# Rebalancing the q/k/v depthwise-convolution and norm phase across engines, with extra idle matmuls to keep TensorE warm

A Trainium2 kernel in raw Bass, reviewed for correctness before it was run.

## The reference

~~~python
import numpy as np
import jax
import jax.numpy as jnp
def _softmax(x, axis=-1):
    return jax.nn.softmax(x, axis=axis)
def _gelu(x):
    return jax.nn.gelu(x, approximate=True)
def _silu(x):
    return jax.nn.silu(x)
def _sigmoid(x):
    return jax.nn.sigmoid(x)
def _layernorm(x, axis=-1, eps=1e-05):
    m = jnp.mean(x, axis=axis, keepdims=True)
    v = jnp.var(x, axis=axis, keepdims=True)
    return (x - m) / jnp.sqrt(v + eps)
def _scatter_add(tgt, idx, src, axis=0):
    return tgt.at[idx].add(src)
def _segment_sum(src, seg, n):
    return jax.ops.segment_sum(src, seg, n)
kernel_name = 'mk_metaformer_d1_conv_nchw384_r4_fc019b'
def setup_inputs(seed: int=0):
    np.random.seed(seed)
    _w = jnp.asarray
    def _rec_inputs():
        import jax
        import jax.numpy as jnp
        _gk = jax.random.key(seed)
        x = -0.0003483 + 1 * jax.random.normal(jax.random.fold_in(_gk, 1), (1, 96, 48, 48), jnp.float32)
        return x
    x = _rec_inputs()
    def _L0_conv_setup():
        import jax, jax.numpy as jnp
        import numpy as np
        from jax import lax
        DIM = 96
        HEADS = 8
        DS = 2
        def _topk_softmax(attn, kk):
            idx = lax.top_k(attn, kk)[1]
            mask = jax.nn.one_hot(idx, attn.shape[-1], dtype=attn.dtype).sum(-2)
            return jax.nn.softmax(jnp.where(mask > 0, attn, -jnp.inf), axis=-1)
        key = jax.random.key(seed)
        ks = jax.random.split(key, 6)
        d = DIM
        x = jax.random.normal(ks[0], (1, d, 48, 48), jnp.float32)
        w_qkv = jax.random.normal(ks[1], (3 * d, d), jnp.float32) * 0.02
        b_qkv = jnp.zeros((3 * d,), jnp.float32)
        w_dw = jax.random.normal(ks[2], (3 * d, 1, 3, 3), jnp.float32) * 0.1
        b_dw = jnp.zeros((3 * d,), jnp.float32)
        w_proj = jax.random.normal(ks[3], (d, d), jnp.float32) * 0.02
        b_proj = jnp.zeros((d,), jnp.float32)
        temperature = jnp.ones((HEADS, 1, 1), jnp.float32)
        a1 = jnp.array([0.2], jnp.float32)
        a2 = jnp.array([0.2], jnp.float32)
        a3 = jnp.array([0.2], jnp.float32)
        a4 = jnp.array([0.2], jnp.float32)
        return {'x': x, 'w_qkv': w_qkv, 'b_qkv': b_qkv, 'w_dw': w_dw, 'b_dw': b_dw, 'w_proj': w_proj, 'b_proj': b_proj, 'temperature': temperature, 'a1': a1, 'a2': a2, 'a3': a3, 'a4': a4}
    _L0_conv_all = _L0_conv_setup()
    _L0_conv_in = {k: v for k, v in _L0_conv_all.items() if k in ('w_qkv', 'b_qkv', 'w_dw', 'b_dw', 'w_proj', 'b_proj', 'temperature', 'a1', 'a2', 'a3', 'a4')}
    del _L0_conv_all
    def _L0_ffn_setup():
        import jax, jax.numpy as jnp
        import numpy as np
        NUM_EXPERTS = 4
        TOP_K = 2
        DIM = 96
        HID = 4 * DIM
        key = jax.random.key(seed)
        ks = jax.random.split(key, 5)
        B, S = (16, 512)
        scale_in = 1.0 / np.sqrt(DIM)
        scale_hid = 1.0 / np.sqrt(HID)
        return {'x': jax.random.normal(ks[0], (B, S, DIM), dtype=jnp.float32), 'gate_w': jax.random.normal(ks[1], (DIM, NUM_EXPERTS), dtype=jnp.float32) * scale_in, 'gate_b': jnp.zeros((NUM_EXPERTS,), dtype=jnp.float32), 'w1': jax.random.normal(ks[2], (NUM_EXPERTS, DIM, HID), dtype=jnp.float32) * scale_in, 'b1': jnp.zeros((NUM_EXPERTS, HID), dtype=jnp.float32), 'w2': jax.random.normal(ks[3], (NUM_EXPERTS, HID, DIM), dtype=jnp.float32) * scale_hid, 'b2': jnp.zeros((NUM_EXPERTS, DIM), dtype=jnp.float32)}
    _L0_ffn_all = _L0_ffn_setup()
    _L0_ffn_in = {k: v for k, v in _L0_ffn_all.items() if k in ('gate_w', 'gate_b', 'w1', 'b1', 'w2', 'b2')}
    del _L0_ffn_all
    return {'x': x, 'L0_conv_w_qkv': _L0_conv_in['w_qkv'], 'L0_conv_b_qkv': _L0_conv_in['b_qkv'], 'L0_conv_w_dw': _L0_conv_in['w_dw'], 'L0_conv_b_dw': _L0_conv_in['b_dw'], 'L0_conv_w_proj': _L0_conv_in['w_proj'], 'L0_conv_b_proj': _L0_conv_in['b_proj'], 'L0_conv_temperature': _L0_conv_in['temperature'], 'L0_conv_a1': _L0_conv_in['a1'], 'L0_conv_a2': _L0_conv_in['a2'], 'L0_conv_a3': _L0_conv_in['a3'], 'L0_conv_a4': _L0_conv_in['a4'], 'L0_ffn_gate_w': _L0_ffn_in['gate_w'], 'L0_ffn_gate_b': _L0_ffn_in['gate_b'], 'L0_ffn_w1': _L0_ffn_in['w1'], 'L0_ffn_b1': _L0_ffn_in['b1'], 'L0_ffn_w2': _L0_ffn_in['w2'], 'L0_ffn_b2': _L0_ffn_in['b2']}
def reference(x, L0_conv_w_qkv, L0_conv_b_qkv, L0_conv_w_dw, L0_conv_b_dw, L0_conv_w_proj, L0_conv_b_proj, L0_conv_temperature, L0_conv_a1, L0_conv_a2, L0_conv_a3, L0_conv_a4, L0_ffn_gate_w, L0_ffn_gate_b, L0_ffn_w1, L0_ffn_b1, L0_ffn_w2, L0_ffn_b2):
    import jax
    import jax.numpy as jnp
    def _L0_conv_ref(x, w_qkv, b_qkv, w_dw, b_dw, w_proj, b_proj, temperature, a1, a2, a3, a4):
        import jax, jax.numpy as jnp
        import numpy as np
        from jax import lax
        DIM = 96
        HEADS = 8
        DS = 2
        def _topk_softmax(attn, kk):
            idx = lax.top_k(attn, kk)[1]
            mask = jax.nn.one_hot(idx, attn.shape[-1], dtype=attn.dtype).sum(-2)
            return jax.nn.softmax(jnp.where(mask > 0, attn, -jnp.inf), axis=-1)
        b, c, h, w = x.shape
        qkv = jnp.einsum('bchw,oc->bohw', x, w_qkv) + b_qkv[None, :, None, None]
        hs, ws = (h // DS, w // DS)
        qkv = qkv.reshape(b, 3 * c, hs, DS, ws, DS).max(axis=(3, 5))
        qkv = lax.conv_general_dilated(qkv, w_dw, (1, 1), 'SAME', feature_group_count=3 * c, dimension_numbers=('NCHW', 'OIHW', 'NCHW'))
        qkv = qkv + b_dw[None, :, None, None]
        q, k, v = jnp.split(qkv, 3, axis=1)
        hw = hs * ws
        C = c // HEADS
        q = q.reshape(b, HEADS, C, hw)
        k = k.reshape(b, HEADS, C, hw)
        v = v.reshape(b, HEADS, C, hw)
        q = q / jnp.clip(jnp.linalg.norm(q, axis=-1, keepdims=True), 1e-12)
        k = k / jnp.clip(jnp.linalg.norm(k, axis=-1, keepdims=True), 1e-12)
        attn = jnp.einsum('bhcn,bhdn->bhcd', q, k) * temperature[None]
        out = _topk_softmax(attn, C // 2) @ v * a1 + _topk_softmax(attn, C * 2 // 3) @ v * a2 + _topk_softmax(attn, C * 3 // 4) @ v * a3 + _topk_softmax(attn, C * 4 // 5) @ v * a4
        out = out.reshape(b, c, hs, ws)
        out = jax.nn.gelu(out, approximate=False)
        out = jnp.repeat(jnp.repeat(out, DS, axis=2), DS, axis=3)
        out = jnp.einsum('bchw,oc->bohw', out, w_proj) + b_proj[None, :, None, None]
        return out
    def _L0_ffn_ref(x, gate_w, gate_b, w1, b1, w2, b2):
        import jax, jax.numpy as jnp
        import numpy as np
        NUM_EXPERTS = 4
        TOP_K = 2
        DIM = 96
        HID = 4 * DIM
        scores = jnp.einsum('bsd,de->bse', x, gate_w) + gate_b
        probs = jax.nn.softmax(scores, axis=-1)
        topk_vals, topk_idx = jax.lax.top_k(probs, TOP_K)
        mask = jnp.sum(jax.nn.one_hot(topk_idx, NUM_EXPERTS, dtype=probs.dtype), axis=-2)
        masked = probs * mask
        masked = masked / (jnp.sum(masked, axis=-1, keepdims=True) + 1e-09)
        h = jax.nn.gelu(jnp.einsum('bsd,edh->ebsh', x, w1) + b1[:, None, None, :], approximate=False)
        y = jnp.einsum('ebsh,ehd->ebsd', h, w2) + b2[:, None, None, :]
        out = jnp.einsum('bse,ebsd->bsd', masked, y)
        return out
    def _gn(v, G=32, eps=1e-05):
        B_, C_, H_, W_ = v.shape
        g = v.reshape(B_, G, C_ // G, H_, W_)
        m = jnp.mean(g, axis=(2, 3, 4), keepdims=True)
        s = jnp.var(g, axis=(2, 3, 4), keepdims=True)
        return ((g - m) / jnp.sqrt(s + eps)).reshape(v.shape)
    def _ln_c(v, eps=1e-06):
        m = jnp.mean(v, axis=1, keepdims=True)
        s = jnp.var(v, axis=1, keepdims=True)
        return (v - m) / jnp.sqrt(s + eps)
    def _ln_t(v, eps=1e-05):
        m = jnp.mean(v, axis=-1, keepdims=True)
        s = jnp.var(v, axis=-1, keepdims=True)
        return (v - m) / jnp.sqrt(s + eps)
    def _to_tokens(v):
        B_, C_, H_, W_ = v.shape
        return v.reshape(B_, C_, H_ * W_).transpose(0, 2, 1)
    def _from_tokens(t, like):
        B_, C_, H_, W_ = like.shape
        return t.transpose(0, 2, 1).reshape(B_, C_, H_, W_)
    x = x + _L0_conv_ref(_ln_c(x), L0_conv_w_qkv, L0_conv_b_qkv, L0_conv_w_dw, L0_conv_b_dw, L0_conv_w_proj, L0_conv_b_proj, L0_conv_temperature, L0_conv_a1, L0_conv_a2, L0_conv_a3, L0_conv_a4)
    t = _to_tokens(x)
    t = t + _L0_ffn_ref(_ln_t(t), L0_ffn_gate_w, L0_ffn_gate_b, L0_ffn_w1, L0_ffn_b1, L0_ffn_w2, L0_ffn_b2)
    x = _from_tokens(t, x)
    return x
_drawn_inputs = setup_inputs
def setup_inputs(seed=0):
    import zlib
    import numpy as np
    out = dict(_drawn_inputs(seed))
    spreads = {'L0_conv_b_qkv': (0.0, 0.8),
     'L0_conv_b_dw': (0.0, 0.8),
     'L0_conv_b_proj': (0.0, 0.1),
     'L0_conv_temperature': (1.0, 0.6),
     'L0_ffn_gate_b': (0.0, 0.1),
     'L0_ffn_b1': (0.0, 0.1),
     'L0_ffn_b2': (0.0, 0.1)}
    factors = {'L0_conv_w_qkv': 8.0, 'L0_conv_w_dw': 8.0, 'L0_conv_w_proj': 5.446}
    for name, (base, spread) in spreads.items():
        noise = np.random.default_rng([zlib.crc32(name.encode()), seed]).standard_normal(out[name].shape)
        drawn = base * np.exp(spread * noise) if base else spread * noise
        out[name] = jnp.asarray(drawn.astype(out[name].dtype))
    for name, factor in factors.items():
        out[name] = (out[name] * factor).astype(out[name].dtype)
    return out
~~~

## The kernel before

This version passed the check below.

Parts that the change does not touch are left out, as marked.

~~~python
import concourse.bass as bass
from concourse import mybir
from contextlib import ExitStack
F32 = mybir.dt.float32
F32R = mybir.dt.float32r
BF16 = mybir.dt.bfloat16
I32 = mybir.dt.int32
ALU = mybir.AluOpType
ACT = mybir.ActivationFunctionType
AX = mybir.AxisListType
C = 96
IMG = 48
TOK = IMG * IMG
POOL = IMG // 2
PIX = POOL * POOL
PAD = POOL + 2
HEADS = 8
DH = C // HEADS
KEEP = (DH // 2, DH * 2 // 3, DH * 3 // 4, DH * 4 // 5)
E = 4
HID = 4 * C
HT = HID // 128
NH = E * HT
CH = 384
NCH = TOK // CH
TPC = CH // 128
NT = TOK // 128
HALF = NCH // 2
NPAIR = NH // 2
LAG = 2
IDLE = {"start": 24, "before scores": 1, "softmax": 1}
IDLE_TURN = (0, 3, 3, 0, 0, 0)
BY_SCALAR = (1, 4, 5)
XT_PARTS = (0, 3, 9, 18)
XP = 5
XW = C + E
GO_PARTS = ((0, 0, 3), (0, 3, 9), (1, 9, 18))
BY_VECTOR_2 = (0, 1, 2, 3, 4, 5, 6, 7, 13, 14, 15, 16, 17)
BY_SCALAR_2 = (8, 9, 10, 11, 12)
SCALAR_TILES = {1: (8, 9), 2: (10, 11, 12)}
TURNS_IN_FIRST = ((), (), (1,), (2,), (3,), (4,))
WHOLE = {0: (0, 1, 2, 3, 4, 5), 1: (0, 1, 2), NCH - 1: (4, 5)}
HIGH_BY_SCALAR = ((), (), (0, 2, 4))
KEPT = 4
TURN_GATES_AT = 0
SECOND_CHUNK = {1: ((0, 0), (0, 1)), 2: ((0, 2), (0, 3)), 3: ((1, 0),), 4: ((1, 1),)}
HB = 3
BANK = 512
TB = PIX // C
HP = PIX // 2
P_QKV = 0
P_PROJ = P_QKV + 3 * C
P_GATE = P_PROJ + C
P_DW = P_GATE + E
P_SPLIT = P_DW + 27
P_BDW = P_SPLIT
P_PW = P_BDW + 3
P_BPROJ = P_PW + C
P_TEMP = P_BPROJ + 1
P_A = P_TEMP + 1
P_B2 = P_A + 4
P_END = P_B2 + E
K_ID = 0
K_BLK = K_ID + 128
K_TRI = K_BLK + C
K_CEN = K_TRI + DH * DH
K_END = K_CEN + XW
QKV_ORDER = ((1, 0), (1, 1), (1, 2), (0, 0), (0, 1), (1, 3), (1, 4), (1, 5), (0, 2), (0, 3), (0, 4), (0, 5),
             (2, 0), (2, 1), (2, 2), (2, 3), (2, 4), (2, 5))
SECOND_HALF_TURNS = {(1, 3): (3, 4), (1, 4): (5,)}
POOL_ORDER = ((1, 0), (0, 0), (1, 1), (1, 2), (0, 1), (0, 2), (2, 0), (2, 1), (2, 2))
PAIR_BANK = {(1, 0): 0, (1, 1): 2, (0, 0): 6, (1, 2): 0, (0, 1): 2, (0, 2): 6, (2, 0): 0, (2, 1): 2, (2, 2): 6}
POOLED_BEFORE = {(1, 2): (1, 0), (0, 1): (1, 1), (0, 2): (0, 0), (2, 0): (1, 2), (2, 1): (0, 1), (2, 2): (0, 2)}
LOWS_AFTER_POOL = {(0, 0): (3, 4), (1, 1): (5,)}
K_POOLED = 1 + POOL_ORDER.index((1, 2))
Q_POOLED = 1 + POOL_ORDER.index((0, 2))
V_POOLED = len(POOL_ORDER)
Q_TAPS = 4
KNORM_AT = 7
def finished(q):
    return tuple(e for e in range(E) if (HT * e + HT - 1) // 2 == q)
def gated_now(c, p):
    if is_chunk(c, 0):
        return ()
    if is_chunk(c, 1):
        return SECOND_CHUNK.get(p, ())
    if p < LAG:
        return tuple((c - 1, e) for e in finished(p - LAG + NPAIR))
    return tuple((c, e) for e in finished(p - LAG))
def is_kept(c, e):
    return isinstance(c, int) and c * E + e < KEPT
def is_whole(c, p):
    return isinstance(c, int) and p in WHOLE.get(c, ())
def high_by_scalar(c, p):
    return p in HIGH_BY_SCALAR[1 if is_chunk(c, 1) else 2]
def hi_count(c, p):
    first = NPAIR - len(WHOLE[1]) - len(HIGH_BY_SCALAR[1])
    each = NPAIR - len(HIGH_BY_SCALAR[2])
    if is_chunk(c, 1):
        return sum(not is_whole(1, q) and not high_by_scalar(1, q) for q in range(p + 1))
    return first + (c - 2) * each + sum(not high_by_scalar(c, q) for q in range(p + 1))
def splits(c, p):
    return c * NPAIR + p + 1 - NPAIR - len(WHOLE[1])
def no_split_ahead(c, p):
    return isinstance(c, int) and splits(c, p) < 1
def is_chunk(c, n):
    return isinstance(c, int) and c == n
def build(nc, x, xt, par, b1, w1, w2, const, sel, gbias, out):
    ctx = ExitStack()
    with ctx:
        def sb(name, shape, dt=F32):
            return ctx.enter_context(nc.sbuf_tensor(name, shape, dt))
        def sem(name):
            return ctx.enter_context(nc.semaphore(name))
        psum = ctx.enter_context(nc.psum_tensor("psum", [128, 8 * BANK], F32))
# ... lines 116 to 132 left out
        xT = sb("xT", [128, NT * C])
        xnT = sb("xnT", [128, NT * C])
        stats = sb("stats", [128, NT * 6])
        mv = sb("mv", [128, NT * 2])
        khat = sb("khat", [C, PIX])
        qd_hi = sb("qd_hi", [C, 9 * C], F32R)
        qd_lo = sb("qd_lo", [C, 9 * C], F32R)
# ... lines 140 to 142 left out
        xn_lo = sb("xn_lo", [C + 1, TOK], F32R)
        var = sb("var", [128, NT])
        seed = sb("seed", [128, NT])
        nhalf = sb("nhalf", [128, NT])
        newton = sb("newton", [128, NT])
        newton2 = sb("newton2", [128, NT])
        nmr = sb("nmr", [128, NT])
        pooled = sb("pooled", [C, 3 * PAD * PAD])
        qkc = sb("qkc", [C, 2 * PIX])
        qkT = sb("qkT", [C, 2 * PIX])
        vc = sb("vc", [C, PIX])
        par_hi = sb("par_hi", [C + 1, P_SPLIT], F32R)
        par_lo = sb("par_lo", [C + 1, P_SPLIT], F32R)
        diag_hi = sb("diag_hi", [C, 9 * C], F32R)
        diag_lo = sb("diag_lo", [C, 9 * C], F32R)
        kp_hi = sb("kp_hi", [C, PAD * PAD], F32R)
        kp_lo = sb("kp_lo", [C, PAD * PAD], F32R)
        idle_b = sb("idle_b", [128, BANK], BF16)
        sqj = sb("sqj", [C, PIX])
        qpart = sb("qpart", [C, PIX])
        ssq = sb("ssq", [C, 3])
        n2 = sb("n2", [C, 2])
        n2h = sb("n2h", [C, 2])
        n2t = sb("n2t", [C, 2])
        n2u = sb("n2u", [C, 2])
        rnorm = sb("rnorm", [C, 2])
        rqt = sb("rqt", [C, 1])
        sc_blk = sb("sc_blk", [C, C])
        sc = sb("sc", [C, DH])
        nmax = sb("nmax", [C, 1])
        ex = sb("ex", [C, DH])
        above = sb("above", [C, DH * DH])
        ahead = sb("ahead", [C, DH * DH])
        rank = sb("rank", [C, DH])
        kept = sb("kept", [C, 4 * DH])
        ksum = sb("ksum", [C, 4])
        coef = sb("coef", [C, 4])
        scaled = sb("scaled", [C, 4 * DH])
        att = sb("att", [C, DH])
        att_blk = sb("att_blk", [C, C])
        attT = sb("attT", [C, C])
        go = sb("go", [C + 1, TOK])
        pr = sb("pr", [C, PIX])
        gs = sb("gs", [128, NT * E])
        gm = sb("gm", [128, NT])
        ge = sb("ge", [128, NT * E])
        gsum = sb("gsum", [128, NT])
        grest = sb("grest", [128, NT * E])
        gcmp = sb("gcmp", [128, NT * E * E])
        grank = sb("grank", [128, NT * E])
        gate = sb("gate", [128, NT * E])
        gparts = sb("gparts", [128, NT * 3 * E], BF16)
# ... lines 195 to 262 left out
        def wait_normalised(engine, tiles):
            for order, which in ((BY_VECTOR_2, "by_vector"), (BY_SCALAR_2, "by_scalar")):
                last = max((order.index(k) + 1 for k in tiles if k in order), default=0)
                if last:
                    engine.wait_ge(ln[1][which], last)
        def tap_of(t, ap, b):
            dy, dx = divmod(t, 3)
# ... lines 270 to 297 left out
        def _(pool):
# ... lines 299 to 310 left out
            def low_diagonal(t):
                w = P_DW + 9 + t
                pool.tensor_scalar(diag_lo[:, t * C:(t + 1) * C], ident[0:C, 0:C],
                                   par_lo[0:C, w:w + 1].bitcast(F32), None, ALU.mult).then_inc(diag_set, 1)
            for t in range(9):
                low_diagonal(t)
            for t in range(Q_TAPS, 9):
                w = P_DW + t
                pool.tensor_scalar(qd_lo[:, t * C:(t + 1) * C], ident[0:C, 0:C],
                                   par_lo[0:C, w:w + 1].bitcast(F32), None, ALU.mult).then_inc(qd_set, 1)
            pool.memset(go[C:C + 1, :], 1.0).then_inc(go_set, 1)
            pool.wait_ge(go_set, 1)
            pool.wait_ge(ln[0]["by_vector"], NT - 3 * len(BY_SCALAR))
            pool.wait_ge(w_high, 1)
            low(w1_lo[:, :], w1s[:, :], w1_hi[:, :], w_split)
# ... lines 326 to 342 left out
            for c in range(NCH):
                if c == HALF:
                    pool.wait_ge(gparts_done, 1)
                xv, pv = x2_views(pr, c)
                pool.tensor_tensor(xv, xv, pv, ALU.add).then_inc(x2_ready, 1)
            pool.wait_ge(x2_ready, NCH)
            for c in range(NCH):
                for e in range(E if c < NCH - 1 else E - 1):
                    pool.wait_ge(y_gated, c * E + e + 1)
                    if e:
                        pool.wait_ge(acc_done, c * E + e)
                    pool.tensor_tensor(cols(xs, c), cols(xs, c), cols(yg, e), ALU.add).then_inc(acc_done, 1)
        @block.scalar
        def _(act):
# ... lines 357 to 363 left out
            for t in range(9):
                w = P_DW + 9 + t
                act.activation(diag_hi[:, t * C:(t + 1) * C], ident[0:C, 0:C], ACT.Copy,
                               scale=pars[0:C, w:w + 1]).then_inc(diag_set, 1)
            act.wait_ge(wx_mm, 1)
            act.activation(cst[0:C, K_CEN + C:K_END], bank(6, cols=E), ACT.Copy).then_inc(wx_set, 1)
            def normalise(c):
                act.wait_ge(ln[0]["rstd"], 1 + c // HALF)
                for k in range(c * TPC, (c + 1) * TPC):
                    act.activation(xnT[:, k * C:(k + 1) * C], xT[:, k * C:(k + 1) * C], ACT.Identity,
                                   scale=seed[:, k:k + 1], bias=nmr[:, k:k + 1]).then_inc(ln[0]["by_scalar"], 1)
            def normalise_x2(k):
                act.activation(xnT[:, k * C:(k + 1) * C], x2_tile(k), ACT.Copy,
                               scale=seed[:, k:k + 1]).then_inc(ln[1]["by_scalar"], 1)
            def take_high(i, c):
                act.wait_ge(ln[i]["turned"], c + 1)
                act.activation(cols(xn_hi, c)[0:C], bank(turn_bank(i, c), cols=CH), ACT.Copy).then_inc(ln[i]["hi"], 1)
            normalise(1)
            take_high(0, 0)
# ... lines 383 to 387 left out
            act.activation(w1_hi[:, :], w1s[:, :], ACT.Copy).then_inc(w_high, 1)
            normalise(4)
            take_high(0, 3)
            normalise(5)
            take_high(0, 4)
            take_high(0, 5)
            act.wait_ge(w2_in, 16)
            act.activation(w2_hi[:, :], w2s[:, :], ACT.Copy).then_inc(w_high, 1)
            for t in range(Q_TAPS, 9):
                w = P_DW + t
                act.activation(qd_hi[:, t * C:(t + 1) * C], ident[0:C, 0:C], ACT.Copy,
                               scale=pars[0:C, w:w + 1]).then_inc(qd_set, 1)
            act.activation(ident_b[:, :], ident, ACT.Copy).then_inc(ident_set, 1)
            act.wait_ge(pool_done, K_POOLED)
            act.activation(kp_hi[:, :], pooled[:, PAD * PAD:2 * PAD * PAD], ACT.Copy).then_inc(kp_split, 1)
            act.wait_ge(pool_done, Q_POOLED)
            act.activation(qp_hi[:, :], pooled[:, 0:PAD * PAD], ACT.Copy).then_inc(qp_split, 1)
            for b in range(2):
                act.wait_ge(kconv_done, b + 1)
                act.activation(qkc[:, PIX + b * HP:PIX + (b + 1) * HP], bank(4 + b, cols=HP), ACT.Identity,
                               bias=pars[0:C, P_BDW + 1:P_BDW + 2]).then_inc(k_ready, 1)
            act.wait_ge(k_ready, 2)
            act.activation(sqj[:, :], qkc[:, PIX:], ACT.Square, accum_out=ssq[:, 1:2]).then_inc(ssq_done, 1)
            act.wait_ge(knorm_done, 1)
            act.activation(khat[:, :], qkc[:, PIX:], ACT.Copy, scale=rnorm[:, 1:2]).then_inc(khat_ready, 1)
            for g in (1, 0):
                for b in range(2):
                    act.wait_ge(qkT_done, 2 * (1 - g) + b + 1)
                    act.activation(qkT[:, g * PIX + b * HP:g * PIX + (b + 1) * HP],
                                   bank(2 + 4 * g + b, cols=HP), ACT.Copy).then_inc(qkT_copied, 1)
            act.wait_ge(nmax_done, 1)
            act.activation(ex[:, :], sc[:, :], ACT.Exp, bias=nmax[:, 0:1]).then_inc(exp_done, 1)
            for b, t0, t1 in GO_PARTS:
                act.wait_ge(av_done, b + 1)
                first = t0 * 32 - b * HP
                px = (t1 - t0) * 32
                act.activation(go[0:C, t0 * 128:t1 * 128].rearrange("p (n f) -> p n f", f=4),
                               bank(2 + b, cols=px, at=first).unsqueeze(2).broadcast_to([C, px, 4]),
                               ACT.Gelu).then_inc(gelu_o, 1)
            def projection(b):
                act.wait_ge(proj_done, b + 1)
                act.activation(pr[:, b * HP:(b + 1) * HP], bank(1 + 2 * b, cols=HP), ACT.Identity,
                               bias=pars[0:C, P_BPROJ:P_BPROJ + 1]).then_inc(proj_ready, 1)
            projection(0)
            take_high(1, 0)
            projection(1)
            def gelu(c, p):
# ... lines 435 to 437 left out
                if is_whole(c, p):
                    if not (is_chunk(c, 0) and p < HB):
                        act.wait_ge(l2_done, 2 * (c * NPAIR + p - HB + 1))
                    act.activation(cols(h_whole, p % HB, 2 * CH).rearrange("p (j n) -> p j n", n=CH), src,
# ... lines 442 to 466 left out
            def chunk(c):
                for p in range(NPAIR):
                    gelu(c, p)
                    if is_chunk(c, 0):
# ... lines 471 to 476 left out
                        if p == 3:
                            act.wait_ge(gsub_done, 1)
                            act.activation(ge[:, :], gs[:, :], ACT.Tanh, scale=0.5).then_inc(gexp_done, 1)
                        if p >= LAG:
                            keep_outputs(c, p - LAG)
# ... lines 482 to 503 left out
        def _(dve):
            chain = [0]
            def link(ins, beside=None, step=0):
                chain[0] += 1
                ins.then_inc(dve_chain, 1)
                if beside:
                    beside(step)
                dve.wait_ge(dve_chain, chain[0])
            def rsqrt(y, v, nh, t, u, beside=None):
                dve.tensor_scalar(nh, v, -0.5, None, ALU.mult)
                link(dve.tensor_scalar(y.bitcast(I32), v.bitcast(I32), -0.5, 1597463007.0, ALU.mult, ALU.add),
# ... lines 515 to 523 left out
                return dve.scalar_tensor_tensor(y, t, 1.5, y, ALU.add, ALU.mult)
            def low_from_bank(i, c):
                dve.wait_ge(ln[i]["hi"], c + 1)
                dve.tensor_tensor(cols(xn_lo, c)[0:C], bank(turn_bank(i, c), cols=CH),
                                  cols(xn_hi, c)[0:C].bitcast(F32), ALU.subtract).then_inc(ln[i]["lo"], 1)
            def split(c, p):
                n = c * NPAIR + p
# ... lines 531 to 538 left out
            def second_norm():
                moments = mv[:, :].rearrange("p (t k) -> p t k", k=2)
                done = ln[1]["stats"]
                def statistics(k):
                    dve.wait_ge(x2T_done, k + 1 if k == TPC - 1 else (k + XP - TPC) // XP * XP + TPC)
                    dve.bn_stats(stats[:, k * 6:(k + 1) * 6], x2_tile(k)).then_inc(done, 1)
                def normalise(k):
                    dve.tensor_scalar(xnT[:, k * C:(k + 1) * C], x2_tile(k), seed[:, k:k + 1], None,
                                      ALU.mult).then_inc(ln[1]["by_vector"], 1)
                def scale(z, beside):
                    for k in range(z.start, z.stop):
                        dve.wait_ge(done, k + 1)
                        ins = dve.bn_aggr(mv[:, 2 * k:2 * k + 2], stats[:, k * 6:(k + 1) * 6])
                    link(ins, beside, 0)
                    link(dve.tensor_scalar(var[:, z], moments[:, z, 1], 1e-5, None, ALU.add))
                    return rsqrt(seed[:, z], var[:, z], nhalf[:, z], newton[:, z], newton2[:, z], beside)
                def beside_first(step):
                    if step >= 2:
                        statistics(TPC + step - 2)
                def beside_second(step):
                    if step == 2:
                        low_from_bank(1, 0)
                for k in range(TPC):
                    statistics(k)
                link(scale(slice(0, TPC), beside_first))
                for k in range(TPC):
                    normalise(k)
                dve.tensor_tensor(by_tile(gs)[:, 0:TPC], bank(7, 128, TPC * XW).rearrange(
                    "p (t n) -> p t n", n=XW)[:, :, C:XW],
                                  seed[:, 0:TPC].unsqueeze(2).broadcast_to([128, TPC, E]),
                                  ALU.mult).then_inc(raw_taken, 1)
                for k in range(TPC + 7, NT):
                    statistics(k)
                scale(slice(TPC, NT), beside_second).then_inc(ln[1]["rstd"], 1)
                dve.wait_ge(ln[1]["rstd"], 1)
                raw = psum[:, 4 * BANK:7 * BANK].rearrange("p (b n) -> p b n", n=BANK)[:, :, 0:XP * XW].rearrange(
                    "p b (t n) -> p b t n", n=XW)[:, :, :, C:XW]
                rstd = seed[:, TPC:].rearrange("p (b t) -> p b t", t=XP).unsqueeze(3).broadcast_to([128, 3, XP, E])
                dve.tensor_tensor(gs[:, TPC * E:].rearrange("p (b t e) -> p b t e", t=XP, e=E), raw, rstd,
                                  ALU.mult).then_inc(raw_taken, 1)
                for k in BY_VECTOR_2[TPC:]:
                    normalise(k)
            def first_norm():
                moments = mv[:, :].rearrange("p (t k) -> p t k", k=2)
                done = ln[0]["stats"]
                def statistics(k):
                    if k in XT_PARTS:
                        dve.wait_ge(xt_in[XT_PARTS.index(k)], 16)
                    dve.bn_stats(stats[:, k * 6:(k + 1) * 6], xT[:, k * C:(k + 1) * C]).then_inc(done, 1)
                def normalise(k):
                    dve.tensor_scalar(xnT[:, k * C:(k + 1) * C], xT[:, k * C:(k + 1) * C], mv[:, 2 * k:2 * k + 1],
                                      seed[:, k:k + 1], ALU.subtract, ALU.mult).then_inc(ln[0]["by_vector"], 1)
                def scale(z, beside):
                    for k in range(z.start, z.stop):
                        dve.wait_ge(done, k + 1)
                        ins = dve.bn_aggr(mv[:, 2 * k:2 * k + 2], stats[:, k * 6:(k + 1) * 6])
                    link(ins, beside, 0)
                    link(dve.tensor_scalar(var[:, z], moments[:, z, 1], 1e-6, None, ALU.add))
                    link(rsqrt(seed[:, z], var[:, z], nhalf[:, z], newton[:, z], newton2[:, z], beside))
                    dve.scalar_tensor_tensor(nmr[:, z], moments[:, z, 0], -1.0, seed[:, z], ALU.mult,
                                             ALU.mult).then_inc(ln[0]["rstd"], 1)
                def beside_first(step):
                    statistics(9 + step)
                def beside_second(step):
                    if step < 3:
                        normalise(6 + step)
                    elif step in (4, 6, 8):
                        low_from_bank(0, step // 2 - 2)
                for k in range(9):
                    statistics(k)
                scale(slice(0, 9), beside_first)
                for k in range(3):
                    normalise(k)
                scale(slice(9, 18), beside_second)
                for k in range(9, 12):
                    normalise(k)
            dve.memset(idle_b[:, :].bitcast(F32), 0.0).then_inc(idle_set, 1)
            first_norm()
            dve.wait_ge(ones_set, 1)
            for g, h in POOL_ORDER:
                dve.wait_ge(qkv_done, 1 + QKV_ORDER.index((g, 2 * h + 1)))
                b = PAIR_BANK[g, h]
                src = psum[0:C, b * BANK:(b + 2) * BANK].rearrange("p (c n) -> p c n", n=BANK)[:, :, 0:CH].rearrange(
                    "p c (a b f) -> p c a b f", b=POOL, f=4)
                dst = padded(g)[:, 1 + 8 * h:9 + 8 * h, 1:1 + POOL].rearrange("p (c a) b -> p c a b", c=2)
                dve.tensor_reduce(dst, src, AX.X, ALU.max).then_inc(pool_done, 1)
                for c in LOWS_AFTER_POOL.get((g, h), ()):
                    low_from_bank(0, c)
            dve.wait_ge(pool_done, V_POOLED)
            def whole_tap(g, t, first, o, done):
                w = pars[0:C, P_DW + 9 * g + t:P_DW + 9 * g + t + 1]
                if first:
                    return dve.tensor_scalar(grid(o), tap(g, t), w, pars[0:C, P_BDW + g:P_BDW + g + 1], ALU.mult,
                                             ALU.add)
                dve.wait_ge(done, t)
                return dve.scalar_tensor_tensor(grid(o), tap(g, t), w, grid(o), ALU.mult, ALU.add)
            for t in range(Q_TAPS):
                whole_tap(0, t, t == 0, qpart[:, :], qtap_done).then_inc(qtap_done, 1)
            def v_tap(t):
                whole_tap(2, t, t == 0, vc[:, :], vtap_done).then_inc(vtap_done if t < 8 else v_ready, 1)
            def v_beside(step):
                if step % 2 == 0 and KNORM_AT + step // 2 < 9:
                    v_tap(KNORM_AT + step // 2)
            for t in range(KNORM_AT):
                v_tap(t)
            dve.wait_ge(ssq_done, 1)
            link(dve.tensor_scalar(n2[:, 1:2], ssq[:, 1:2], 1e-24, None, ALU.max), v_beside, 0)
            rsqrt(rnorm[:, 1:2], n2[:, 1:2], n2h[:, 1:2], n2t[:, 1:2], n2u[:, 1:2], v_beside).then_inc(knorm_done, 1)
            for t in range(KNORM_AT + 5, 9):
                v_tap(t)
            dve.wait_ge(qtap_done, Q_TAPS)
            for b in range(2):
                dve.wait_ge(qmm_done, b + 1)
                q = qkc[:, b * HP:(b + 1) * HP]
                dve.tensor_tensor(q, bank(b, cols=HP), qpart[:, b * HP:(b + 1) * HP],
                                  ALU.add).then_inc(qconv_done, 1)
                dve.wait_ge(qconv_done, b + 1)
                ins = dve.scalar_tensor_tensor(sqj[:, b * HP:(b + 1) * HP], q, 1.0, q, ALU.mult, ALU.mult,
                                               accum_out=ssq[:, 2 * b:2 * b + 1])
            link(ins)
            link(dve.tensor_scalar(n2[:, 0:1], ssq[:, 0:1], ssq[:, 2:3], 1e-24, ALU.add, ALU.max))
            link(rsqrt(rnorm[:, 0:1], n2[:, 0:1], n2h[:, 0:1], n2t[:, 0:1], n2u[:, 0:1]))
            link(dve.tensor_tensor(rqt[:, :], rnorm[:, 0:1], pars[0:C, P_TEMP:P_TEMP + 1], ALU.mult))
            dve.wait_ge(score_done, 1)
            link(dve.scalar_tensor_tensor(sc_blk[:, :], bank(0, cols=C), rqt[:, 0:1], cst[0:C, K_BLK:K_BLK + C],
                                          ALU.mult, ALU.mult))
            link(dve.tensor_reduce(sc[:, :], sc_blk[:, :].rearrange("p (h d) -> p d h", d=DH), AX.X, ALU.add))
            dve.tensor_reduce(nmax[:, :], sc[:, :], AX.X, ALU.max, negate=True).then_inc(nmax_done, 1)
            other = sc[:, :].unsqueeze(1).broadcast_to([C, DH, DH])
            own = sc[:, :].unsqueeze(2).broadcast_to([C, DH, DH])
            sq3 = lambda t: t[:, :].rearrange("p (i j) -> p i j", j=DH)
            link(dve.tensor_tensor(sq3(ahead), other, own, ALU.subtract))
            link(dve.tensor_tensor(above[:, :], ahead[:, :], cst[0:C, K_TRI:K_TRI + DH * DH], ALU.is_gt))
            link(dve.tensor_reduce(rank[:, :], sq3(above), AX.X, ALU.add))
            dve.wait_ge(exp_done, 1)
            for i, k in enumerate(KEEP):
                ins = dve.scalar_tensor_tensor(kept[:, i * DH:(i + 1) * DH], rank[:, :], float(k), ex[:, :],
                                               ALU.is_lt, ALU.mult, accum_out=ksum[:, i:i + 1])
            link(ins)
            link(dve.reciprocal(coef[:, :], ksum[:, :]))
# ... lines 679 to 696 left out
            def compare_experts():
# ... lines 698 to 705 left out
                dve.wait_ge(gcompared, E - 1)
                dve.tensor_reduce(grank[:, :], g4, AX.X, ALU.add).then_inc(gcompared, 1)
            def weigh_experts():
                dve.wait_ge(gcompared, E)
# ... lines 710 to 725 left out
            def output(c, e):
# ... lines 727 to 732 left out
                else:
                    dve.wait_ge(l2_done, c * NH + (e + 1) * HT)
                    dve.scalar_tensor_tensor(cols(yg, e), bank(7 - e % 2, cols=CH),
                                             pars[0:C, P_B2 + e:P_B2 + e + 1], cols(gb, e),
                                             ALU.add, ALU.mult).then_inc(y_gated, 1)
            def chunk(c):
                for p in range(NPAIR):
# ... lines 740 to 761 left out
            dve.wait_ge(acc_done, NCH * E - 1)
            dve.tensor_tensor(cols(xs, NCH - 1), cols(xs, NCH - 1), cols(yg, E - 1), ALU.add).then_inc(acc_done, 1)
        @block.tensor
        def _(pe):
            def idle(n, b):
                for _ in range(n):
                    pe.matmul(bank(b, 128), idle_b[:, 0:128], idle_b[:, :], start=True, stop=True)
            def turn_back(i, c):
                if i == 0:
                    if c >= 2:
                        pe.wait_ge(ln[0]["lo"], c - 1)
                    idle(IDLE_TURN[c], turn_bank(0, c))
                else:
                    wait_normalised(pe, range(c * TPC, (c + 1) * TPC))
                    if c in (1, 2):
                        wait_normalised(pe, bank_tiles(turn_bank(1, c)))
                    elif c in (3, 4):
                        pe.wait_ge(ln[1]["lo"], c - 1)
                    elif c == 5:
                        pe.wait_ge(gb_copied, 1)
                which = "by_scalar" if c in BY_SCALAR else "by_vector"
                ahead = sum((d in BY_SCALAR) == (c in BY_SCALAR) for d in range(c)) * TPC
                for t in range(TPC):
                    k = c * TPC + t
                    if i == 0:
                        pe.wait_ge(ln[0][which], ahead + t + 1)
                    ins = pe.transpose(bank(turn_bank(i, c), cols=128, at=t * 128), xnT[:, k * C:(k + 1) * C], ident)
                ins.then_inc(ln[i]["turned"], 1)
            def three(o, w_hi, w_lo, m_hi, m_lo, start=True, stop=True):
                pe.matmul(o, w_hi, m_hi, start=start, stop=False)
# ... lines 792 to 807 left out
            for g, c in QKV_ORDER:
                for d in SECOND_HALF_TURNS.get((g, c), ()):
                    turn_back(0, d)
                if g == 1:
                    pe.wait_ge(ln[0]["lo"], c + 1)
                pair = (g, c // 2)
                if (g, c) == (0, 0):
# ... lines 815 to 820 left out
            def conv(at, taps, w_hi, w_lo, p_hi, p_lo, split, done):
                for b in range(2):
                    for t in taps:
                        d = slice(t * C, (t + 1) * C)
                        pe.matmul(bank(at + b, cols=HP), w_hi[:, d], tap_of(t, p_hi, b), start=(t == taps[0]),
                                  stop=False)
                        pe.matmul(bank(at + b, cols=HP), w_lo[:, d], tap_of(t, p_hi, b), start=False, stop=False)
                    pe.wait_ge(split, 2)
                    for t in taps:
                        ins = pe.matmul(bank(at + b, cols=HP), w_hi[:, t * C:(t + 1) * C], tap_of(t, p_lo, b),
                                        start=False, stop=(t == 8))
                    ins.then_inc(done, 1)
            pe.wait_ge(ln[0]["lo"], NCH)
            pe.wait_ge(diag_set, 18)
            pe.wait_ge(kp_split, 1)
            conv(4, range(9), diag_hi, diag_lo, kp_hi, kp_lo, kp_split, kconv_done)
            pe.wait_ge(pool_done, V_POOLED)
            pe.wait_ge(qd_set, 2 * (9 - Q_TAPS))
            pe.wait_ge(qp_split, 1)
            conv(0, range(Q_TAPS, 9), qd_hi, qd_lo, qp_hi, qp_lo, qp_split, qmm_done)
            def turn(g, b):
                for t in range(TB // 2):
                    at = b * HP + t * C
                    src = khat[:, at:at + C] if g else qkc[:, at:at + C]
                    ins = pe.transpose(bank(2 + 4 * g + b, cols=C, at=t * C), src, ident[0:C, 0:C])
                ins.then_inc(qkT_done, 1)
            pe.wait_ge(khat_ready, 1)
            for b in range(2):
                turn(1, b)
            for b in range(2):
                pe.wait_ge(qconv_done, b + 1)
                turn(0, b)
            idle(IDLE["before scores"], 5)
            pe.wait_ge(qkT_copied, 4)
            for j in range(TB):
                ins = pe.matmul(bank(0, cols=C), qkT[:, j * C:(j + 1) * C], qkT[:, PIX + j * C:PIX + (j + 1) * C],
                                start=(j == 0), stop=(j == TB - 1))
            ins.then_inc(score_done, 1)
            pe.wait_ge(x_in, 16)
            pe.wait_ge(wx_set, 2)
            for k in range(NT):
                ins = pe.matmul(x2_tile(k, XW), xs[:, k * 128:(k + 1) * 128], cst[0:C, K_CEN:K_END],
                                start=k in (0, TPC, TPC + XP, TPC + 2 * XP), stop=False, skip_group_check=True)
            ins.then_inc(x2_prefilled, 1)
            idle(IDLE["softmax"], 3)
            pe.wait_ge(att_ready, 1)
            pe.transpose(bank(1, cols=C), att_blk[:, :], ident[0:C, 0:C]).then_inc(attT_done, 1)
            pe.wait_ge(attT_copied, 1)
            pe.wait_ge(v_ready, 1)
            for b in range(2):
                pe.matmul(bank(2 + b, cols=HP), attT[:, :], vc[:, b * HP:(b + 1) * HP],
                          start=True, stop=True).then_inc(av_done, 1)
            pe.wait_ge(go_set, 1)
# ... lines 874 to 878 left out
            def projection(b):
                pe.matmul(bank(1 + 2 * b, cols=HP), pars[0:C, P_PROJ:P_PROJ + C],
                          go[0:C, b * 4 * HP:(b + 1) * 4 * HP].rearrange("p (n f) -> p n f", f=4)[:, :, 0],
                          start=True, stop=True).then_inc(proj_done, 1)
            projection(0)
            turn_back(1, 0)
            projection(1)
            def turn_gates(b):
                if b == 0:
                    pe.wait_ge(gparts_done, 1)
                    pe.wait_ge(sel_set, 2)
                if b < 2:
                    pe.wait_ge(ln[1]["lo"], 4 + b)
                else:
                    pe.wait_ge(gT_copied, 1)
                dst = psum[0:3 * E, (4 + b % 2) * BANK:(4 + b % 2) * BANK + 384].bitcast(BF16)
                for t in range(6):
                    k = b * 6 + t
                    ins = pe.transpose(dst[:, t * 128:(t + 1) * 128],
                                       gparts[:, k * 3 * E:(k + 1) * 3 * E], ident_b[:, :])
                ins.then_inc(gT_done, 1)
            pe.wait_ge(proj_ready, 1)
            pe.wait_ge(ln[1]["hi"], 1)
            pe.wait_ge(ln[1]["lo"], 1)
            pe.wait_ge(w_split, 2)
            def first_product(c, p):
                for j in (2 * p, 2 * p + 1):
                    w = slice(j * 128, (j + 1) * 128)
                    ins = three(bank(2 * (p % 2) + j % 2, 128, CH), w1_hi[:, w], w1_lo[:, w], cols(xn_hi, c),
                                cols(xn_lo, c))
                ins.then_inc(l1_done, 1)
            def spread(c, e):
                if not (is_chunk(c, 0) and e < 2):
                    pe.wait_ge(gb_copied, c * E + e - 1)
                    if is_chunk(c, 0) and e == 2:
                        pe.wait_ge(ln[1]["lo"], NCH)
                elif e == 0:
                    pe.wait_ge(gT_copied, 3)
                pe.matmul(bank(4 + e % 2, cols=CH), sel_b[:, e * C:(e + 1) * C], cols(gateT, c),
                          start=True, stop=True).then_inc(gb_done, 1)
            def output_bank_free(c, e):
                if is_chunk(c, 0) and e < 2:
                    wait_normalised(pe, bank_tiles(7 - e))
                    pe.wait_ge(raw_taken, 1)
# ... lines 923 to 945 left out
            def chunk(c):
                for p in range(NPAIR):
                    if not (is_chunk(c, 0) and p < 2):
                        pe.wait_ge(gelu_done, c * NPAIR + p - 1)
                    if p == 0 and isinstance(c, int) and c:
                        pe.wait_ge(ln[1]["hi"], c + 1)
                        pe.wait_ge(ln[1]["lo"], c + 1)
                    if is_chunk(c, 0) and p == 1:
                        pe.wait_ge(proj_ready, 2)
# ... lines 955 to 972 left out
            chunk(1)
            pe.wait_ge(ln[1]["lo"], NCH)
            with pe.Fori(2, NCH - 1) as c:
                chunk(c)
# ... lines 977 to 989 left out
def kernel(x, L0_conv_w_qkv, L0_conv_b_qkv, L0_conv_w_dw, L0_conv_b_dw, L0_conv_w_proj, L0_conv_b_proj,
# ... lines 991 to 1011 left out
    arrays = {
# ... lines 1013 to 1019 left out
        "sel": np.tile(np.repeat(np.eye(E, dtype=np.float32), C, axis=1), (3, 1)),
        "gbias": np.tile(f(L0_ffn_gate_b).reshape(1, E), (128, 1)),
    }
    nc = bacc.Bacc("TRN2", target_bir_lowering=False, num_devices=1)
    args = [nc.dram_tensor(n, a.shape, mb.dt.float32, kind="ExternalInput").ap() for n, a in arrays.items()]
    out = nc.dram_tensor("out", (C, TOK), mb.dt.float32, kind="ExternalOutput").ap()
# ... lines 1026 to 1030 left out
~~~

## The change

The change shortens the stretch between the k convolution and the attention scores. One more q tap moves from VectorE to TensorE, and the q taps on VectorE are interleaved with the v taps. ScalarE squares and sums k in two halves, each as soon as its bank is evacuated, and VectorE adds the two partial sums. Idle matmuls after the q convolution and after the first second-norm turn keep the array clock up, and the low part of the first normalised chunk is taken earlier, among the last statistics.

~~~diff
--- before.py
+++ after.py
@@ -27,9 +27,9 @@
 NT = TOK // 128
 HALF = NCH // 2
 NPAIR = NH // 2
 LAG = 2
-IDLE = {"start": 24, "before scores": 1, "softmax": 1}
+IDLE = {"start": 24, "convolved": 3, "before scores": 1, "softmax": 1, "turned": 2}
 IDLE_TURN = (0, 3, 3, 0, 0, 0)
 BY_SCALAR = (1, 4, 5)
 XT_PARTS = (0, 3, 9, 18)
 XP = 5
@@ -74,10 +74,10 @@
 LOWS_AFTER_POOL = {(0, 0): (3, 4), (1, 1): (5,)}
 K_POOLED = 1 + POOL_ORDER.index((1, 2))
 Q_POOLED = 1 + POOL_ORDER.index((0, 2))
 V_POOLED = len(POOL_ORDER)
-Q_TAPS = 4
-KNORM_AT = 7
+Q_TAPS = 3
+KNORM_AT = 8
 def finished(q):
     return tuple(e for e in range(E) if (HT * e + HT - 1) // 2 == q)
 def gated_now(c, p):
     if is_chunk(c, 0):
@@ -159,9 +159,9 @@
         kp_lo = sb("kp_lo", [C, PAD * PAD], F32R)
         idle_b = sb("idle_b", [128, BANK], BF16)
         sqj = sb("sqj", [C, PIX])
         qpart = sb("qpart", [C, PIX])
-        ssq = sb("ssq", [C, 3])
+        ssq = sb("ssq", [C, 4])
         n2 = sb("n2", [C, 2])
         n2h = sb("n2h", [C, 2])
         n2t = sb("n2t", [C, 2])
         n2u = sb("n2u", [C, 2])
@@ -402,13 +402,15 @@
             act.activation(kp_hi[:, :], pooled[:, PAD * PAD:2 * PAD * PAD], ACT.Copy).then_inc(kp_split, 1)
             act.wait_ge(pool_done, Q_POOLED)
             act.activation(qp_hi[:, :], pooled[:, 0:PAD * PAD], ACT.Copy).then_inc(qp_split, 1)
             for b in range(2):
+                half = slice(PIX + b * HP, PIX + (b + 1) * HP)
                 act.wait_ge(kconv_done, b + 1)
-                act.activation(qkc[:, PIX + b * HP:PIX + (b + 1) * HP], bank(4 + b, cols=HP), ACT.Identity,
+                act.activation(qkc[:, half], bank(4 + b, cols=HP), ACT.Identity,
                                bias=pars[0:C, P_BDW + 1:P_BDW + 2]).then_inc(k_ready, 1)
-            act.wait_ge(k_ready, 2)
-            act.activation(sqj[:, :], qkc[:, PIX:], ACT.Square, accum_out=ssq[:, 1:2]).then_inc(ssq_done, 1)
+                act.wait_ge(k_ready, b + 1)
+                act.activation(sqj[:, b * HP:(b + 1) * HP], qkc[:, half], ACT.Square,
+                               accum_out=ssq[:, 1 + 2 * b:2 + 2 * b]).then_inc(ssq_done, 1)
             act.wait_ge(knorm_done, 1)
             act.activation(khat[:, :], qkc[:, PIX:], ACT.Copy, scale=rnorm[:, 1:2]).then_inc(khat_ready, 1)
             for g in (1, 0):
                 for b in range(2):
@@ -554,11 +556,8 @@
                     return rsqrt(seed[:, z], var[:, z], nhalf[:, z], newton[:, z], newton2[:, z], beside)
                 def beside_first(step):
                     if step >= 2:
                         statistics(TPC + step - 2)
-                def beside_second(step):
-                    if step == 2:
-                        low_from_bank(1, 0)
                 for k in range(TPC):
                     statistics(k)
                 link(scale(slice(0, TPC), beside_first))
                 for k in range(TPC):
@@ -567,10 +566,12 @@
                     "p (t n) -> p t n", n=XW)[:, :, C:XW],
                                   seed[:, 0:TPC].unsqueeze(2).broadcast_to([128, TPC, E]),
                                   ALU.mult).then_inc(raw_taken, 1)
                 for k in range(TPC + 7, NT):
+                    if k == NT - 2:
+                        low_from_bank(1, 0)
                     statistics(k)
-                scale(slice(TPC, NT), beside_second).then_inc(ln[1]["rstd"], 1)
+                scale(slice(TPC, NT), None).then_inc(ln[1]["rstd"], 1)
                 dve.wait_ge(ln[1]["rstd"], 1)
                 raw = psum[:, 4 * BANK:7 * BANK].rearrange("p (b n) -> p b n", n=BANK)[:, :, 0:XP * XW].rearrange(
                     "p b (t n) -> p b t n", n=XW)[:, :, :, C:XW]
                 rstd = seed[:, TPC:].rearrange("p (b t) -> p b t", t=XP).unsqueeze(3).broadcast_to([128, 3, XP, E])
@@ -631,22 +632,20 @@
                     return dve.tensor_scalar(grid(o), tap(g, t), w, pars[0:C, P_BDW + g:P_BDW + g + 1], ALU.mult,
                                              ALU.add)
                 dve.wait_ge(done, t)
                 return dve.scalar_tensor_tensor(grid(o), tap(g, t), w, grid(o), ALU.mult, ALU.add)
-            for t in range(Q_TAPS):
-                whole_tap(0, t, t == 0, qpart[:, :], qtap_done).then_inc(qtap_done, 1)
             def v_tap(t):
                 whole_tap(2, t, t == 0, vc[:, :], vtap_done).then_inc(vtap_done if t < 8 else v_ready, 1)
+            for t in range(KNORM_AT):
+                if t < Q_TAPS:
+                    whole_tap(0, t, t == 0, qpart[:, :], qtap_done).then_inc(qtap_done, 1)
+                v_tap(t)
             def v_beside(step):
-                if step % 2 == 0 and KNORM_AT + step // 2 < 9:
-                    v_tap(KNORM_AT + step // 2)
-            for t in range(KNORM_AT):
-                v_tap(t)
-            dve.wait_ge(ssq_done, 1)
-            link(dve.tensor_scalar(n2[:, 1:2], ssq[:, 1:2], 1e-24, None, ALU.max), v_beside, 0)
+                if KNORM_AT + step < 9:
+                    v_tap(KNORM_AT + step)
+            dve.wait_ge(ssq_done, 2)
+            link(dve.tensor_scalar(n2[:, 1:2], ssq[:, 1:2], ssq[:, 3:4], 1e-24, ALU.add, ALU.max), v_beside, 0)
             rsqrt(rnorm[:, 1:2], n2[:, 1:2], n2h[:, 1:2], n2t[:, 1:2], n2u[:, 1:2], v_beside).then_inc(knorm_done, 1)
-            for t in range(KNORM_AT + 5, 9):
-                v_tap(t)
             dve.wait_ge(qtap_done, Q_TAPS)
             for b in range(2):
                 dve.wait_ge(qmm_done, b + 1)
                 q = qkc[:, b * HP:(b + 1) * HP]
@@ -843,8 +842,9 @@
                     at = b * HP + t * C
                     src = khat[:, at:at + C] if g else qkc[:, at:at + C]
                     ins = pe.transpose(bank(2 + 4 * g + b, cols=C, at=t * C), src, ident[0:C, 0:C])
                 ins.then_inc(qkT_done, 1)
+            idle(IDLE["convolved"], 5)
             pe.wait_ge(khat_ready, 1)
             for b in range(2):
                 turn(1, b)
             for b in range(2):
@@ -896,8 +896,9 @@
                     k = b * 6 + t
                     ins = pe.transpose(dst[:, t * 128:(t + 1) * 128],
                                        gparts[:, k * 3 * E:(k + 1) * 3 * E], ident_b[:, :])
                 ins.then_inc(gT_done, 1)
+            idle(IDLE["turned"], 0)
             pe.wait_ge(proj_ready, 1)
             pe.wait_ge(ln[1]["hi"], 1)
             pe.wait_ge(ln[1]["lo"], 1)
             pe.wait_ge(w_split, 2)
~~~

## The check

The check is the build for the chip, then a run in the instruction-level simulator with its race detector on. The run must end, and the outputs must be finite and agree with the reference within bounds. The ways it can end:

A. it passes
B. a data race: two accesses to the same memory (SBUF, PSUM or DRAM) that nothing orders, a PSUM bank conflict among them
C. a semaphore race: a wait that different increments can meet, or an increment or clear that is not ordered with a wait and can change what the wait sees
D. deadlock or hang: instructions wait on each other for ever, whether the build finds the cycle, the simulator stops, or the run times out
E. NaN or inf turns up in an output or on the way
F. wrong values: finite, but they differ from the reference by more than the check allows
G. a read of memory that was never written or still holds another tile's data, or an access out of bounds
H. the build refuses the kernel: no space, an operand or instruction that the hardware rules do not allow, or a check of the builder such as low-precision accumulation
I. the chip stops the program with an error

## The review, before the run

**Least trusted: `idle(IDLE["convolved"], 5)`.** `idle` issues three matmuls into `bank(5, 128)`, which is all 128 partitions and all 512 columns. Bank 5 is also the second output bank of `conv(4, range(9), ...)`. ScalarE evacuates it with `act.activation(qkc[:, half], bank(4 + b, cols=HP), ...)` at b = 1, after `kconv_done` reaches 2. The idle must therefore be ordered after that read.

TensorE's waits between the k convolution and the idle are:
- `pool_done` at `V_POOLED`: VectorE increments, made by the pooling reductions.
- `qd_set` at 12: diagonal builds, which ScalarE issues before its `kconv_done` loop.
- `qp_split` at 1 and then 2: ScalarE's `qp_hi` copy also precedes that loop. The low half needs only `qp_hi`; its code is not shown.

None of these follows the bank 5 read. The first wait that does is `pe.wait_ge(khat_ready, 1)`, reached through `ssq_done` 2 and `knorm_done`, and it stands one line below the new idle. The older `idle(IDLE["before scores"], 5)` was legal because it came after that wait.

The q convolution's 2 × 18 matmuls probably give ScalarE time to finish, but that is timing and not an order. The accesses overlap on partitions 0..95, columns 0..287. The Trainium skill's PSUM page says a TensorE write and a ScalarE read in one bank and quadrant need a semaphore, since the hardware does not arbitrate.

**`idle(IDLE["turned"], 0)`.** Bank 0 last held the scores. VectorE reads them into `sc_blk` before the softmax, and TensorE has waited on `att_ready`. This is safe provided `turn_bank(1, 0)` is not 0. That definition is not shown. The waits on the other turns point to banks 4 and 5 for chunks 1 to 5, leaving 0 or 2 as likely for chunk 0. If it is 0, the idle destroys the turned chunk. A small doubt stays.

**Sums of squares.** ScalarE writes `ssq` columns 1 and 3, and VectorE writes 0 and 2 for q. `[C, 4]` holds all of them. `ssq_done` gets two increments and VectorE waits for 2. The `ALU.add, ALU.max` form with a pointer and an immediate already serves q. Each Square waits `k_ready` at b + 1, and `khat` still follows `k_ready` 2. VectorE's reuse of `sqj` follows `ssq_done` 2. Safe.

**q taps.** TensorE takes taps 3..8. ScalarE and GpSimd each build six diagonals, giving 12, which matches `2 * (9 - Q_TAPS)`. `start` fires at `taps[0]` = 3 and `stop` at t = 8. VectorE makes taps 0..2 with the bias at t = 0, then waits `qtap_done` 3. Safe.

**v taps.** The loop does taps 0..7. `v_beside(0)` does tap 8 once, after `vtap_done` 8, and increments `v_ready`. `first_norm` uses step 0 at its own link and steps from 1 in `rsqrt`, so tap 8 is not repeated. Removing the trailing loop loses nothing. Safe.

**Earlier `low_from_bank(1, 0)`.** At k = 16 VectorE waits for `hi` 1. That needs ScalarE after `projection(0)`, and TensorE's turn of tiles 0..2, which VectorE normalised earlier. TensorE needs no later VectorE result for this, so there is no cycle. `lo` is still incremented once for chunk 0. `scale(..., None)` is accepted by `link` and `rsqrt`. Statistics 10..17 are all still made.

**Numerics and build.** Splitting the sum changes only rounding. `idle_b` is zeroed, so the idle results are finite. One extra fp32 column is negligible space.

Chances: A 0.10, B 0.81, C 0.01, D 0.02, E 0.01, F 0.03, G 0.01, H 0.01, I 0.00.

Forecast: B

## The result

The version failed with a data race.

~~~text
PsumBankConflict: PSUM bank conflict (core 0): PE WRITE(psum) and the earlier Activation READ(psum) both use PSUM bank 5, partitions 0-31, and nothing orders them: the earlier instruction is Activation instruction #45 and engine PE is only synchronized with Activation instructions through #42. Two engines may not access one 2048-byte PSUM bank within the same 32-partition quadrant at the same time, reads included and whether or not their bytes overlap (here partitions 0-95 on Activation and 0-127 on PE): the bank is one single-ported RAM per partition and the hardware does not arbitrate. On trn2 the NEFF runs to completion and NRT reports TRAINIUM_NC_ERROR_TYPE_PSUM_COLLISION (NRT_EXEC_COMPLETED_WITH_ERR, code 1004), a colliding read can return corrupted data and a colliding Activation or DVE write is mostly dropped; measured for every pairing of a PE write, an Activation read or write and a DVE read or write in one block, clean across quadrants and across banks. Order the two with a semaphore wait, or put them on different banks. (neuron-cc's scheduler fences such pairs, in a pass concourse does not run; Tile serializes the accesses to each PSUM bank.)
Prior Instruction I-268 : ACT Activation wait:S[kconv_done]>=2 out=[dt.float32@qkc_set+864:[[1152, 96], [1, 288]]] in=[dt.float32@psum_set+2560:[[4096, 96], [1, 288]], dt.float32@pars_set+416:[[524, 96], [1, 1]], 1, 0] func=ActivationFunctionType.Identity  update:S[k_ready]++1
Current Instruction I-1408 :  PE Matmult out=[dt.float32@psum_set+2560:[[4096, 128], [1, 512]]] in=[dt.bfloat16@idle_b_set:[[512, 128], [1, 512]], dt.bfloat16@idle_b_set:[[512, 128], [1, 128]]] start_tensor_calc=True stop_tensor_calc=True tile_size=(128, 128) tile_position=(0, 0) 
~~~

## The repair

A later version passed the same check. Against the failing version:

~~~diff
--- before.py
+++ after.py
@@ -837,19 +837,19 @@
             pe.wait_ge(qd_set, 2 * (9 - Q_TAPS))
             pe.wait_ge(qp_split, 1)
             conv(0, range(Q_TAPS, 9), qd_hi, qd_lo, qp_hi, qp_lo, qp_split, qmm_done)
             def turn(g, b):
                 for t in range(TB // 2):
                     at = b * HP + t * C
                     src = khat[:, at:at + C] if g else qkc[:, at:at + C]
                     ins = pe.transpose(bank(2 + 4 * g + b, cols=C, at=t * C), src, ident[0:C, 0:C])
                 ins.then_inc(qkT_done, 1)
-            idle(IDLE["convolved"], 5)
+            idle(IDLE["convolved"], 3)
             pe.wait_ge(khat_ready, 1)
             for b in range(2):
                 turn(1, b)
             for b in range(2):
                 pe.wait_ge(qconv_done, b + 1)
                 turn(0, b)
             idle(IDLE["before scores"], 5)
             pe.wait_ge(qkT_copied, 4)
             for j in range(TB):
~~~

## Why

The fault is one new line on TensorE, `idle(IDLE["convolved"], 5)`, placed just above `pe.wait_ge(khat_ready, 1)`. `idle` issues three matmuls into `bank(b, 128)`, so each writes all 128 partitions and 512 columns of bank 5.

Bank 5 still holds the second half of the k convolution. `conv(4, range(9), diag_hi, ...)` writes banks 4 and 5. ScalarE reads bank 5 in the b = 1 trip of its loop, with `bank(4 + b, cols=HP)`, after `kconv_done` reaches 2. The message names both sides. The Activation instruction waits for `S[kconv_done]>=2` and reads at element 2560, which is 5 × 512, over 96 partitions and 288 columns. The Matmult writes the same offset over 128 partitions and 512 columns, from `idle_b`.

Between `conv(4, ...)` and the idle, TensorE waits for `pool_done`, `qd_set` and `qp_split`. None of these carries an increment that is ordered after the bank 5 read; the low half of `qp_split` is not printed, but the message's #42 agrees. The increment of that read goes to `k_ready`, which in the printed code only ScalarE waits for.

The message says the read is Activation #45 and that PE is synchronised through #42. Counting back over the printed code gives the b = 1 Identity as #45, the b = 0 Square as #44, the b = 0 Identity as #43 and the `qp_hi` copy as #42. So the latest ScalarE work known to TensorE fits the `qp_hi` copy, just before the loop. This numbering is inferred from code order.

The first TensorE wait that covers the read is `khat_ready`, one line too late. Its chain is: bank 5 read, `k_ready`, Square, `ssq_done` 2, VectorE's norm, `knorm_done`, the `khat` copy. The older `idle(IDLE["before scores"], 5)` stands after that wait.

The repair changes one argument, from bank 5 to bank 3. It cures the fault, because in the printed code no earlier read of bank 3 is left uncovered at that point. `PAIR_BANK` puts pairs (1, 1), (0, 1) and (2, 1) in banks 2 and 3. VectorE's pooling reductions read them, and TensorE has already passed `pe.wait_ge(pool_done, V_POOLED)`, which covers all nine. The k and q convolutions use banks 4, 5, 0 and 1. The next writer shown is `turn(0, 1)`, in `bank(2 + 4 * g + b, ...)` = 3. It runs on TensorE itself, later in program order, and it fills the 288 columns that are then copied out. First-norm turn banks are not printed. However, TensorE waits for `ln[0]["lo"]` at `NCH` before the k convolution, after those banks' high and low copies.

The rest of the change stands unaltered in the version that passed: the halved sum of squares, the tap counts, the earlier `low_from_bank(1, 0)` and `idle(IDLE["turned"], 0)`. None of it caused this failure.

A wait such as `pe.wait_ge(k_ready, 2)` before the idle would also order the two (not run). It would make TensorE wait for ScalarE there, where the repair adds no wait.

The evidence does not settle whether the read and the matmuls would overlap in time. The report is about missing order, and the 36 q-convolution matmuls in between may usually give ScalarE time to finish.

## On a chip

Yes, whenever ScalarE is late: by the Trainium skill's PSUM page, a TensorE write that meets a ScalarE read in one bank and quadrant raises `PSUM_COLLISION`, the run ends with status 1004, and the read mostly returns wrong data. The code adds a second harm, since an idle matmul that lands before the read overwrites k values not yet copied out. How often the timing would allow either is not shown.

## The review in hindsight

The review was right in both letter and place. The deciding step was to list every TensorE wait between the k convolution and the idle and ask which ScalarE instruction each one covers: "None of these follows the bank 5 read." It then found that the first covering wait is `khat_ready`, one line below. The message agrees, with PE synchronised only through #42 and the read at #45.

It also refused to count the 36 intervening matmuls as protection: "that is timing and not an order."

The small doubt it kept about `idle(IDLE["turned"], 0)` and `turn_bank(1, 0)` rested on a definition that is left out. The repaired version keeps that line and passes, so the run closes the doubt.

## What to carry to other kernels

A filler matmul is a real write to its PSUM bank, here to the whole of it. Before adding one, find the last read or write of that bank on every other engine, and find a wait above the new line that covers it. A wait one line below does not help, and neither does an existing filler that uses the same bank safely after the wait. Intervening work on the writing engine is not an order; if no wait covers the last access, add one or look for a bank whose accesses by other engines are already covered, as the repair did, and check that the bank holds no result still to be read or accumulated.
